# A change to a kernel

A Trainium2 kernel in raw Bass. Each change is traced through the code before it is run; then its result is given, and at the end why.

## The inputs

From the reference program:

~~~python
kernel_name = 'mk_xattn_ffn_d1_seqx_r4_cef4a8'
~~~

The reference program's inputs, by name, type and shape:

~~~text
x: float32 [16, 256, 512]
ctx_2048: float32 [16, 256, 512]
L0_xattn_Wq: float32 [256, 256]
L0_xattn_bq: float32 [256]
L0_xattn_Wk: float32 [256, 256]
L0_xattn_bk: float32 [256]
L0_xattn_Wv: float32 [256, 256]
L0_xattn_bv: float32 [256]
L0_xattn_Wo: float32 [256, 256]
L0_xattn_bo: float32 [256]
L0_ffn_A: float32 [8, 64, 512]
L0_ffn_B: float32 [8, 512, 64]
L0_ffn_Wr: float32 [8, 512]
L0_ffn_br: float32 [8]
~~~

## The kernel

This version passes the check below. Parts that the changes do not touch are left out, as marked.

~~~python
from contextlib import ExitStack
import concourse.bass as bass
from concourse import mybir
F32 = mybir.dt.float32
F32R = mybir.dt.float32r
ALU = mybir.AluOpType
ACT = mybir.ActivationFunctionType
X_AXIS = mybir.AxisListType.X
P = 128
BATCHES, C, T = 16, 256, 512
HEADS, KC = 16, 16
SCALE = float(KC) ** -0.5
E, R, D = 8, 64, 512
EPS = 1e-5
CH = C // P
DCH = D // P
QUADS = HEADS // 4
PIECES = T // P
STEPS = QUADS * PIECES
LAG = 6
UNITS = 4 * STEPS
SPLIT_ROWS = 96
FULL_ROWS = SPLIT_ROWS + 2
NORM = 14
QUAD_NORM = [0, 3, 7, 10]
ROUTE = 10
BLOCKS = T // 32
PADS_BEFORE = [0, 2, 4, 7, 10]
V_ROW = 3 * (KC + 1) + 32
BANK_TURNS = [
# ... lines 31 to 34 left out
FIRST_TILE_OUT = [(1, 1), (2, 0), (2, 1), (2, 3), (3, 0), (3, 1)]
SECOND_TILE_OUT = [(3, 3), (4, 0), (4, 1), (4, 3), (5, 0), (5, 1)]
Q0, K0, V0 = [(5, 3), (6, 0), (6, 1)], [(6, 3), (7, 0), (7, 1)], [(8, 3), (9, 0), (9, 1)]
Q1, K1, V1 = [(7, 3), (8, 0), (8, 1)], [(11, 3), (12, 0), (12, 1)], [(13, 0), (13, 1)]
TURN_MAX = [(4, 1), (8, 1), (12, 1)]
OUT0, OUT1 = [(9, 3), (10, 0), (10, 1)], [(10, 3), (11, 0), (11, 1)]
FIRST_FULL, LAST_FULL = 3, BATCHES - 3
class Iteration:
    def __init__(self, b, looped=False):
        self.b, self.looped = b, looped
    def live(self, offset):
        return self.looped or 0 <= self.b + offset < BATCHES
def counts(n):
    return not isinstance(n, int) or n > 0
def stand_alone(eng, sem):
    eng.sem_inc(sem, 1)
def run_iterations(eng, body):
    for b in range(-1, FIRST_FULL):
        body(Iteration(b))
    with eng.Fori(FIRST_FULL, LAST_FULL + 1) as b:
        body(Iteration(b, looped=True))
    for b in range(LAST_FULL + 1, BATCHES + 2):
        body(Iteration(b))
def xattn_experts(nc, x, ctx_in, wq_t, wk_t, wv_t, wo_t, bq, bk, bv, bo, a_t, b_t, wr_t, br, out):
    with ExitStack() as stack:
        def sb(name, shape, dt=F32):
            return stack.enter_context(nc.sbuf_tensor(name, shape, dt))
        def bank(name):
            return stack.enter_context(nc.psum_tensor(name, [P, 512], F32))
        def sem(name):
            return stack.enter_context(nc.semaphore(name))
        def split(name, shape):
            return sb(f"{name}_hi", shape, F32R), sb(f"{name}_lo", shape, F32R)
# ... lines 68 to 104 left out
        xn2_t_parts = hidden_t_parts = split("turned_rows", [P, CH, DCH, P])
        stats1 = sb("stats1", [P, CH, 6])
        mean_var1 = sb("mean_var1", [P, CH, 2])
        var_eps1 = sb("var_eps1", [P, CH])
        rstd1 = sb("rstd1", [P, CH])
# ... lines 110 to 180 left out
        y_done = sem("y_done")
        stats1_done = sem("stats1_done")
        var1_done = sem("var1_done")
        rstd1_done = sem("rstd1_done")
# ... lines 185 to 191 left out
        def heads_part(part, c):
            return xn_parts[part][:, 1, :] if c else heads0_parts[part][:, :]
        def quad_v(q):
            return v_ones[:, q, :, 0:4 * (KC + 1)].rearrange("p s (i k) -> p s i k", k=KC + 1)
# ... lines 196 to 212 left out
        def _(sp):
            def load_x(b):
                sp.dma_start(xn[:, :, :], x_view[b, :, :, :]).then_inc(x_in, 16)
            def load_ctx(b):
                sp.dma_start(ctx_raw[:, :, :], ctx_view[b, :, :, :]).then_inc(ctx_in_sem, 16)
# ... lines 218 to 227 left out
                def stack_part(to, part, places):
                    for n in places:
                        sp.dma_start(to[16 * n:16 * n + 16, heads, :].bitcast(F32),
                                     part[rows, c, :].bitcast(F32)).then_inc(stack_in[q], 16)
# ... lines 232 to 244 left out
            def stack_max(b, q):
                sp.wait_ge(max_lo_done, b * 4 + (q + 1))
                for n in range(2):
                    row = SPLIT_ROWS + n
                    to = q_stack[row:row + 1, 4 * q:4 * q + 4, :].rearrange("o h (s t) -> o (h s) t", t=P)
                    sp.dma_start(to.bitcast(F32), max_rows[:, n, :].bitcast(F32)).then_inc(max_rows_in[q], 16)
            def store(b, t):
                sp.wait_ge(y_done, b * 2 + (t + 1))
                stand_alone(sp, passed)
                sp.dma_start(out_view[b, :, t, :], y_out[:, t, :]).then_inc(out_stored[t], 16)
# ... lines 255 to 260 left out
            def iteration(it):
# ... lines 262 to 272 left out
                if it.live(-2):
                    store(b - 2, 1)
                if not it.looped and b == 1:
                    sp.wait_ge(weights_lo_done, len(first_splits))
                if it.live(-1):
# ... lines 278 to 296 left out
        def _(pool):
# ... lines 298 to 310 left out
            def set_zeros(to, q):
                nc.gpsimd.memset(to[0:SPLIT_ROWS, 4 * q:4 * q + 4, :].bitcast(F32), 0.0).then_inc(pads_set, 1)
            def set_ones(q):
                nc.gpsimd.memset(k_stack[SPLIT_ROWS:FULL_ROWS, 4 * q:4 * q + 4, :].bitcast(F32),
                                 1.0).then_inc(pads_set, 1)
            def set_pads(q):
                n = PADS_BEFORE[q]
                set_zeros(q_stack, q)
                pool.wait_ge(pads_set, n + 1)
                set_zeros(k_stack, q)
                pool.wait_ge(pads_set, n + 2)
                if q > 1:
                    set_ones(q)
                    pool.wait_ge(pads_set, n + 3)
# ... lines 325 to 327 left out
            def bias_v(b, q):
                pool.wait_ge(v_plain_done, b * 2 + 2)
                if counts(b * STEPS + (4 * q + 4 - STEPS)):
                    pool.wait_ge(pv_done, b * STEPS + (4 * q + 4 - STEPS))
                stand_alone(pool, passed)
                bias = bv_sb[:, 64 * q:64 * q + 64].rearrange("p (i k) -> p i k", k=KC)
                nc.gpsimd.tensor_tensor(
                    quad_v(q)[:, :, :, 0:KC], v_plain[:, :, 64 * q:64 * q + 64].rearrange("p s (i k) -> p s i k", k=KC),
                    bias.unsqueeze(1).to_broadcast([P, PIECES, 4, KC]), ALU.add).then_inc(v_ones_done, 1)
            def low_rest(raw, parts, c, need_sem, need, done):
                pool.wait_ge(need_sem, need)
                stand_alone(pool, passed)
                nc.gpsimd.tensor_tensor(parts[1][:, c, :], raw[:, c, :], parts[0][:, c, :],
                                        ALU.subtract).then_inc(done, 1)
            def heads_low(batch):
                pool.wait_ge(heads_hi_done, batch * 2 + 1)
                stand_alone(pool, passed)
                nc.gpsimd.tensor_tensor(heads_part(1, 0), heads_out[:, :], heads_part(0, 0),
                                        ALU.subtract).then_inc(heads_lo_done[0], 1)
            def split_ctx(batch):
                for c in range(CH):
                    low_rest(ctx_raw, ctx_parts, c, ctx_hi_done, batch * 2 + (c + 1), ctx_lo_done)
            def split_weights(splits, n):
                for (hi, lo), raw in splits:
                    pool.wait_ge(weights_hi_done, n + 1)
                    nc.gpsimd.tensor_tensor(lo[:, :, :], raw, hi[:, :, :], ALU.subtract).then_inc(weights_lo_done, 1)
                    n += 1
            def root(b, stats, mean_var, var_eps, rstd, stats_sem, need, var_sem, var_count, rstd_sem):
                pool.wait_ge(stats_sem, need)
                stand_alone(pool, passed)
                nc.gpsimd.tensor_scalar(var_eps, mean_var, EPS, None, ALU.add).then_inc(var_sem, 1)
                pool.wait_ge(var_sem, var_count)
                nc.gpsimd.tensor_tensor(rstd, var_eps, minus_half[:, 0:rstd.shape[1]],
                                        ALU.pow).then_inc(rstd_sem, 1)
# ... lines 362 to 376 left out
            def root1(batch):
                root(batch, stats1, mean_var1[:, :, 1], var_eps1[:, :], rstd1[:, :], stats1_done,
                     batch * 4 + 4, var1_done, batch + 1, rstd1_done)
            def iteration(it):
                b = it.b
                if not it.looped and b == 0:
                    first_iteration()
                    return
# ... lines 385 to 391 left out
                if it.live(-1):
                    heads_low(b - 1)
                if not it.looped and b == -1:
                    pool.wait_ge(rstd1_done, 1)
                    split_weights(first_splits, 0)
# ... lines 397 to 410 left out
        def _(act):
            def exps(batch, step, i):
                act.wait_ge(s2_ready, batch * UNITS + (4 * step + i + 1))
                if i == 0:
                    if counts(batch * STEPS + (step - 1)):
                        act.wait_ge(pv_done, batch * STEPS + (step - 1))
                nc.scalar.activation(probs[:, step % 2, i, :], s2_bank[i % 2][:, :], ACT.Exp,
                                     scale=SCALE).then_inc(exp_done, 1)
            def high_part(batch, name, hi, bias, chunk, n):
                act.wait_ge(qk_ready, batch * 4 + (n + 1))
                for q in (2 * chunk, 2 * chunk + 1):
                    if counts(batch * 96):
                        act.wait_ge(stack_in[q], batch * 96)
                nc.scalar.activation(hi[:, chunk, :], bank_of[name][:, :], ACT.Identity,
                                     bias=bias[:, chunk:chunk + 1]).then_inc(qk_hi_done, 1)
            def v_out(batch, half):
                act.wait_ge(v_ready, batch * 2 + (half + 1))
                if counts(batch * 4):
                    act.wait_ge(v_ones_done, batch * 4)
                nc.scalar.copy(v_plain[:, 2 * half:2 * half + 2, :].rearrange("p s c -> p (s c)"),
                               bank_of[f"v{half}"][:, :]).then_inc(v_plain_done, 1)
            def max_high(batch, q):
                act.wait_ge(max_turned, batch * 4 + (q + 1))
                if q:
                    act.wait_ge(max_rows_in[q - 1], batch * 32 + 32)
                else:
                    if counts(batch * 32):
                        act.wait_ge(max_rows_in[QUADS - 1], batch * 32)
                nc.scalar.copy(max_rows[:, 0, :], bank_of[f"max{q}"][0:4 * PIECES, 0:P]).then_inc(max_hi_done, 1)
            def x_turn(batch, t):
                act.wait_ge(x_turned, batch * 2 + (t + 1))
                if counts(batch * 2):
                    act.wait_ge(y_ready, batch * 2)
                nc.scalar.copy(xn2_t_parts[0][:, t, :, :].rearrange("p d r -> p (d r)"),
                               bank_of[f"x_turn{t}"][:, :]).then_inc(xn2_t_hi_done, 1)
            def hidden_turn(batch, t):
                act.wait_ge(hidden_turned, batch * 2 + (t + 1))
                act.wait_ge(hidden_ready, batch * 2 + 2)
                nc.scalar.copy(hidden_t_parts[0][:, t, :, :].rearrange("p d r -> p (d r)"),
                               bank_of[f"hidden_turn{t}"][:, :]).then_inc(hidden_t_hi_done, 1)
            def ctx_high(batch, c):
                act.wait_ge(ctx_in_sem, batch * 16 + 16)
                if counts(batch * 2):
                    act.wait_ge(v_ready, batch * 2)
                nc.scalar.copy(ctx_parts[0][:, c, :], ctx_raw[:, c, :]).then_inc(ctx_hi_done, 1)
            def xn_high(batch, c):
                act.wait_ge(xn_done, batch * 2 + (c + 1))
                if counts(batch * 4 - 1):
                    act.wait_ge(qk_ready, batch * 4 - 1)
                if counts(batch * 2 - 4):
                    act.wait_ge(out_ready, batch * 2 - 4)
                nc.scalar.copy(xn_parts[0][:, c, :], xn[:, c, :]).then_inc(xn_hi_done, 1)
            def heads_high(batch, c, last_use):
                act.wait_ge(norm_done, batch * NORM + (QUAD_NORM[2 * c + 1] + 4))
                if counts(batch * 2):
                    act.wait_ge(out_ready, batch * 2)
                if last_use:
                    act.wait_ge(qk_ready, batch * 4 + 11)
                nc.scalar.copy(heads_part(0, c), heads_out[:, :]).then_inc(heads_hi_done, 1)
            def split_weights(splits):
                for (hi, _), raw in splits:
                    nc.scalar.copy(hi[:, :, :], raw).then_inc(weights_hi_done, 1)
            def logits_out(batch):
                act.wait_ge(logits_ready, batch + 1)
                if counts(batch):
                    act.wait_ge(logit_turned, batch)
                nc.scalar.activation(logits_t[:, :], bank_of["logits"][0:E, 0:CH * P], ACT.Identity,
                                     bias=br_sb[:, 0:1]).then_inc(logits_t_done, 1)
            def logit_exp(batch):
                act.wait_ge(route_done, batch * ROUTE + 3)
                nc.scalar.activation(exp_logit[:, :, :], below_top[:, :, :], ACT.Exp).then_inc(exp_logit_done, 1)
            def iteration(it):
                b = it.b
                if not it.looped and b == 0:
                    act.wait_ge(later_weights_in, 16 * len(later_loads))
                    split_weights(later_splits)
                for s in range(STEPS):
                    for i in range(5):
# ... lines 489 to 507 left out
                        if it.live(1):
# ... lines 509 to 522 left out
                            if (s, i) == (13, 3):
                                v_out(b + 1, 1)
                        if not it.looped and b == 0 and (s, i) == (LAG, 0):
                            act.wait_ge(weights_lo_done, len(first_splits) + 3)
                        if i < 4 and s < LAG and it.live(-1):
                            exps(b - 1, s + STEPS - LAG, i)
                        if i < 4 and s >= LAG and it.live(0):
                            exps(b, s - LAG, i)
            act.wait_ge(first_weights_in, 16 * len(first_loads))
            split_weights(first_splits[:1])
            for c in range(CH):
                xn_high(0, c)
            split_weights(first_splits[1:2])
            for c in range(CH):
                ctx_high(0, c)
            split_weights(first_splits[2:])
            run_iterations(act, iteration)
        @block.vector
        def _(dve):
            def set_zeros(to):
                nc.vector.memset(to[0:SPLIT_ROWS, 0:4, :].bitcast(F32), 0.0).then_inc(first_zeros_set, 1)
            def row_max(batch, q, piece, i):
                dve.wait_ge(s1_ready, batch * UNITS + (16 * q + 4 * piece + i + 1))
                nc.vector.tensor_reduce(neg_max[:, q, i, piece:piece + 1], s1_bank[i % 2][:, :], X_AXIS, ALU.max,
                                        negate=True).then_inc(max_done, 1)
            def max_low(batch, q):
                dve.wait_ge(max_hi_done, batch * 4 + (q + 1))
                nc.vector.tensor_tensor(max_rows[:, 1, :], bank_of[f"max{q}"][0:4 * PIECES, 0:P], max_rows[:, 0, :],
                                        ALU.subtract).then_inc(max_lo_done, 1)
            def low_part(batch, name, hi, lo, bias, chunk, n):
                dve.wait_ge(qk_hi_done, batch * 4 + (n + 1))
                nc.vector.scalar_tensor_tensor(
                    out=lo[:, chunk, :], in0=bank_of[name][:, :], scalar=bias[:, chunk:chunk + 1],
                    in1=hi[:, chunk, :], op0=ALU.add, op1=ALU.subtract).then_inc(qk_lo_done, 1)
            def turn_quad(batch, q):
                first = batch * NORM + QUAD_NORM[q]
                if counts(first):
                    dve.wait_ge(norm_done, first)
                dve.wait_ge(pv_done, batch * STEPS + (4 * q + 4))
                nc.vector.transpose(turned[:, :, :].rearrange("p n k -> p (n k)"),
                                    pv_bank[:, :]).then_inc(norm_done, 1)
            def normalise(batch, q):
                first = batch * NORM + QUAD_NORM[q]
                dve.wait_ge(norm_done, first + 1)
                nc.vector.reciprocal(inv_sum[:, :, :], turned[:, :, KC:KC + 1]).then_inc(norm_done, 1)
                dve.wait_ge(norm_done, first + 2)
                half = slice(KC * (q % 2), KC * (q % 2) + KC)
                nc.vector.tensor_tensor(normed[:, :, half], turned[:, :, 0:KC],
                                        inv_sum[:, :, :].to_broadcast([P, BLOCKS, KC]),
                                        ALU.mult).then_inc(norm_done, 1)
            def turn_back(batch, q):
                dve.wait_ge(norm_done, batch * NORM + (QUAD_NORM[q] + 3))
                if q == 3:
                    dve.wait_ge(heads_lo_done[0], batch + 1)
                elif counts(batch):
                    dve.wait_ge(heads_lo_done[1], batch)
                nc.vector.transpose(heads_out[:, :],
                                    normed[:, :, :].rearrange("p n k -> p (n k)")).then_inc(norm_done, 1)
            def heads_low(batch):
                dve.wait_ge(heads_hi_done, batch * 2 + 2)
                nc.vector.tensor_tensor(heads_part(1, 1), heads_out[:, :], heads_part(0, 1),
                                        ALU.subtract).then_inc(heads_lo_done[1], 1)
            def low_rest(raw, parts, c, need_sem, need, done):
                dve.wait_ge(need_sem, need)
                nc.vector.tensor_tensor(parts[1][:, c, :], raw[:, c, :], parts[0][:, c, :],
                                        ALU.subtract).then_inc(done, 1)
            def turned_low(parts, name, t, need_sem, need, done):
                dve.wait_ge(need_sem, need)
                hi, lo = (part[:, t, :, :].rearrange("p d r -> p (d r)") for part in parts)
                nc.vector.tensor_tensor(lo, bank_of[f"{name}{t}"][:, :], hi, ALU.subtract).then_inc(done, 1)
            def statistics(c, source, stats, done):
                nc.vector.bn_stats(stats[:, c, :], source[:, c, :]).then_inc(done, 1)
            def mean_variance(batch, c, stats, mean_var, done):
                dve.wait_ge(done, batch * 4 + (2 * c + 1))
                stand_alone(dve, passed)
                nc.vector.bn_aggr(mean_var[:, c, :], stats[:, c, :]).then_inc(done, 1)
            def scale_rows(c, to, source, mean_var, rstd, done):
                nc.vector.tensor_scalar(to[:, c, :], source[:, c, :], mean_var[:, c, 0:1], rstd[:, c:c + 1],
                                        ALU.subtract, ALU.mult).then_inc(done, 1)
            def statistics1(batch, c):
                dve.wait_ge(x_in, batch * 16 + 16)
                statistics(c, xn, stats1, stats1_done)
            def layernorm1(batch, c):
                dve.wait_ge(rstd1_done, batch + 1)
                scale_rows(c, xn, xn, mean_var1, rstd1, xn_done)
            def residual(batch, c):
                dve.wait_ge(out_ready, batch * 2 + (c + 1))
                dve.wait_ge(x_again_in, batch * 16 + 16)
                nc.vector.scalar_tensor_tensor(
                    out=x2[:, c, :], in0=bank_of[f"out{c}"][:, :], scalar=bo_sb[:, c:c + 1],
                    in1=x2[:, c, :], op0=ALU.add, op1=ALU.add).then_inc(x2_done, 1)
            def statistics2(batch, c):
                dve.wait_ge(x2_done, batch * 2 + (c + 1))
                statistics(c, x2, stats2, stats2_done)
            def layernorm2(batch, c):
                dve.wait_ge(rstd2_done, batch * 2 + (c + 1))
                if counts(batch * 16):
                    dve.wait_ge(out_stored[c], batch * 16)
                scale_rows(c, xn2, x2, mean_var2, rstd2, xn2_done)
            def route_start(batch):
                n = batch * ROUTE
                wide = [P, CH, E]
                dve.wait_ge(logit_turned, batch + 1)
                nc.vector.tensor_copy(logit[:, :, :],
                                      bank_of["logit_turn"][:, 0:CH * E].rearrange("p (t e) -> p t e", t=CH)
                                      ).then_inc(route_done, 1)
                dve.wait_ge(route_done, n + 1)
                nc.vector.tensor_reduce(top[:, :, :], logit[:, :, :], X_AXIS, ALU.max).then_inc(route_done, 1)
                dve.wait_ge(route_done, n + 2)
                nc.vector.tensor_tensor(below_top[:, :, :], logit[:, :, :], top[:, :, :].to_broadcast(wide),
                                        ALU.subtract).then_inc(route_done, 1)
                nc.vector.tensor_tensor(is_top[:, :, :], logit[:, :, :], top[:, :, :].to_broadcast(wide),
                                        ALU.is_equal).then_inc(route_done, 1)
            def route_choice(batch):
                n = batch * ROUTE
                wide = [P, CH, E]
                dve.wait_ge(route_done, n + 4)
                nc.vector.tensor_tensor(top_rank[:, :, :], is_top[:, :, :], rank[:, :, :],
                                        ALU.mult).then_inc(route_done, 1)
                dve.wait_ge(route_done, n + 5)
                nc.vector.tensor_reduce(best_rank[:, :, :], top_rank[:, :, :], X_AXIS,
                                        ALU.max).then_inc(route_done, 1)
                dve.wait_ge(route_done, n + 6)
                nc.vector.tensor_tensor(chosen[:, :, :], top_rank[:, :, :], best_rank[:, :, :].to_broadcast(wide),
                                        ALU.is_equal).then_inc(route_done, 1)
            def route_gate(batch):
                n = batch * ROUTE
                wide = [P, CH, E]
                dve.wait_ge(exp_logit_done, batch + 1)
                nc.vector.tensor_reduce(exp_sum[:, :, :], exp_logit[:, :, :], X_AXIS,
                                        ALU.add).then_inc(route_done, 1)
                dve.wait_ge(route_done, n + 8)
                nc.vector.reciprocal(weight[:, :, :], exp_sum[:, :, :]).then_inc(route_done, 1)
                dve.wait_ge(route_done, n + 9)
                nc.vector.scalar_tensor_tensor(
                    out=gate[:, :, :], in0=chosen[:, :, :], scalar=1.0 / R, in1=weight[:, :, :].to_broadcast(wide),
                    op0=ALU.mult, op1=ALU.mult).then_inc(route_done, 1)
            def gate_hidden(batch, t):
                dve.wait_ge(route_done, batch * ROUTE + ROUTE)
                dve.wait_ge(hidden_ready, batch * 2 + (t + 1))
                nc.vector.tensor_tensor(
                    hidden[:, t, :].rearrange("p (e r) -> p e r", e=E),
                    bank_of[f"hidden{t}"][:, :].rearrange("p (e r) -> p e r", e=E),
                    gate[:, t, :].unsqueeze(2).to_broadcast([P, E, R]), ALU.mult).then_inc(hidden_done, 1)
            def result(batch, t):
                dve.wait_ge(y_ready, batch * 2 + (t + 1))
                nc.vector.tensor_tensor(y_out[:, t, :], bank_of[f"y{t}"][:, :], x2[:, t, :],
                                        ALU.add).then_inc(y_done, 1)
            def iteration(it):
                b = it.b
                if not it.looped and b == 0:
                    dve.wait_ge(later_weights_in, 16 * len(later_loads))
                for s in range(STEPS):
                    for i in range(4):
                        if it.live(0):
                            row_max(b, s // PIECES, s % PIECES, i)
                        if it.live(-2):
                            if (s, i) == (0, 0):
                                route_gate(b - 2)
                            if (s, i) == (0, 1):
                                gate_hidden(b - 2, 0)
                            if (s, i) == (0, 2):
                                gate_hidden(b - 2, 1)
                            if (s, i) in ((1, 1), (3, 0)):
                                turned_low(hidden_t_parts, "hidden_turn", s // 2, hidden_t_hi_done,
                                           b * 2 + (s // 2 - 3), hidden_t_lo_done)
                            if (s, i) in ((4, 0), (6, 0)):
                                result(b - 2, s // 2 - 2)
                        if it.live(-1):
                            if (s, i) in ((2, 3), (6, 3)):
                                turn_quad(b - 1, s // 4 + 2)
                            if (s, i) in ((1, 2), (5, 0), (7, 1)):
                                normalise(b - 1, {1: 1, 5: 2, 7: 3}[s])
                            if (s, i) == (0, 3):
                                max_low(b - 1, 3)
                            if (s, i) in ((2, 0), (8, 1)):
                                turn_back(b - 1, 1 if s == 2 else 3)
                            if (s, i) in ((11, 1), (12, 0)):
                                mean_variance(b - 1, s - 11, stats2, mean_var2, stats2_done)
                            if (s, i) == (9, 2):
                                heads_low(b - 1)
                            if (s, i) in ((10, 2), (11, 2)):
                                residual(b - 1, s - 10)
                            if (s, i) in ((11, 0), (11, 3)):
                                statistics2(b - 1, i // 3)
                            if (s, i) in ((12, 1), (13, 0)):
                                layernorm2(b - 1, s - 12)
                            if (s, i) in ((13, 1), (14, 1)):
                                turned_low(xn2_t_parts, "x_turn", s - 13, xn2_t_hi_done, b * 2 + (s - 14),
                                           xn2_t_lo_done)
                            if (s, i) == (15, 2):
                                route_start(b - 1)
                            if (s, i) == (15, 3):
                                route_choice(b - 1)
                        if it.live(0):
                            if (s, i) in ((4, 3), (8, 3), (12, 2)):
                                max_low(b, s // 4 - 1)
                            if (s, i) in ((10, 3), (14, 3)):
                                turn_quad(b, s // 4 - 2)
                            if (s, i) == (14, 0):
                                normalise(b, 0)
                        if it.live(1) and it.live(0):
                            if (s, i) in ((3, 2), (4, 1)):
                                layernorm1(b + 1, s - 3)
                        if it.live(2):
                            if (s, i) in ((14, 3), (15, 1)):
                                mean_variance(b + 2, s - 14, stats1, mean_var1, stats1_done)
                            if (s, i) in ((14, 2), (15, 0)):
                                statistics1(b + 2, s - 14)
                        if it.live(1):
                            if (s, i) == (7, 0):
                                low_part(b + 1, "q0", q_hi, q_lo, bq_sb, 0, 0)
                            if (s, i) == (7, 3):
                                low_part(b + 1, "k0", k_hi, k_lo, bk_sb, 0, 1)
                            if (s, i) == (9, 0):
                                low_part(b + 1, "q1", q_hi, q_lo, bq_sb, 1, 2)
                            if (s, i) == (13, 2):
                                low_part(b + 1, "k1", k_hi, k_lo, bk_sb, 1, 3)
            set_zeros(q_stack)
            for c in range(CH):
                statistics1(0, c)
                mean_variance(0, c, stats1, mean_var1, stats1_done)
            set_zeros(k_stack)
            for c in range(CH):
                layernorm1(0, c)
            for c in range(CH):
                low_rest(xn, xn_parts, c, xn_hi_done, c + 1, xn_lo_done)
            for c in range(CH):
                low_rest(ctx_raw, ctx_parts, c, ctx_hi_done, c + 1, ctx_lo_done)
            dve.wait_ge(first_weights_in, 16 * len(first_loads))
            dve.wait_ge(ident_set, 6)
            run_iterations(dve, iteration)
        @block.tensor
        def _(pe):
            def scores_for_max(batch, s, i):
                q, head, rows = s // PIECES, 4 * (s // PIECES) + i, slice(P * (s % PIECES), P * (s % PIECES) + P)
                if s % PIECES == 0 and i == 0:
                    pe.wait_ge(stack_in[q], batch * 96 + 96)
                if counts(batch * UNITS + (4 * s + i - 1)):
                    pe.wait_ge(max_done, batch * UNITS + (4 * s + i - 1))
                nc.tensor.matmul(s1_bank[i % 2][:, :], q_stack[0:SPLIT_ROWS, head, rows],
                                 k_stack[0:SPLIT_ROWS, head, :], start=True, stop=True).then_inc(s1_ready, 1)
            def scores_less_max(batch, s, i):
                q, head, rows = s // PIECES, 4 * (s // PIECES) + i, slice(P * (s % PIECES), P * (s % PIECES) + P)
                if s % PIECES == 0 and i == 0:
                    pe.wait_ge(max_rows_in[q], batch * 32 + 32)
                if counts(batch * UNITS + (4 * s + i - 1)):
                    pe.wait_ge(exp_done, batch * UNITS + (4 * s + i - 1))
                nc.tensor.matmul(s2_bank[i % 2][:, :], k_stack[0:FULL_ROWS, head, rows],
                                 q_stack[0:FULL_ROWS, head, :], start=True, stop=True).then_inc(s2_ready, 1)
            def probs_times_v(batch, s):
                q, piece = s // PIECES, s % PIECES
                if piece == 0:
                    pe.wait_ge(v_ones_done, batch * 4 + (q + 1))
                    last = QUAD_NORM[q - 1] if q else QUAD_NORM[QUADS - 1] - NORM
                    if counts(batch * NORM + (last + 1)):
                        pe.wait_ge(norm_done, batch * NORM + (last + 1))
                pe.wait_ge(exp_done, batch * UNITS + (4 * s + 4))
                for i in range(4):
                    v_at = (KC + 1) * i
                    last = nc.tensor.matmul(pv_bank[32 * i:32 * i + 32, :], v_ones[:, q, piece, v_at:v_at + 32],
                                            probs[:, s % 2, i, :], start=piece == 0, stop=piece == PIECES - 1)
                last.then_inc(pv_done, 1)
            def products(chunks):
                return [(part, other, chunk) for part, other in ((0, 0), (0, 1), (1, 0)) for chunk in range(chunks)]
            def project(name, weights, source, c, n):
                part, w_part, kc = products(CH)[n]
                return nc.tensor.matmul(bank_of[name][:, :], weights[w_part][:, kc, P * c:P * c + P],
                                        source[part][:, kc, :], start=n == 0, stop=n == len(products(CH)) - 1)
            def query(it, c, share):
                b = it.b
                if share == 0:
                    if c == 1:
                        pe.wait_ge(qk_lo_done, b * 4 + 5)
                    elif it.live(-2):
                        pe.wait_ge(y_done, b * 2 - 3)
                    elif it.live(0):
                        pe.wait_ge(qk_lo_done, b * 4 + 4)
                    pe.wait_ge(xn_hi_done, b * 2 + 4)
                    if not it.looped and b == -1:
                        pe.wait_ge(weights_lo_done, 1)
                for n in range(2 * share, 2 * share + 2):
                    if n >= 4:
                        pe.wait_ge(xn_lo_done, b * 2 + (n - 1))
                    last = project(f"q{c}", wq_parts, xn_parts, c, n)
                if share == 2:
                    last.then_inc(qk_ready, 1)
            def key(it, c, share):
                b = it.b
                if share == 0:
                    if c == 1:
                        pe.wait_ge(qk_lo_done, b * 4 + 7)
                    elif it.live(-2):
                        pe.wait_ge(y_done, b * 2 - 2)
                    elif it.live(-1):
                        pe.wait_ge(max_lo_done, b * 4)
                    elif it.live(0):
                        pe.wait_ge(v_plain_done, b * 2 + 1)
                    pe.wait_ge(ctx_lo_done, b * 2 + 4)
                    if not it.looped and b == -1:
                        pe.wait_ge(weights_lo_done, 2)
                for n in range(2 * share, 2 * share + 2):
                    last = project(f"k{c}", wk_parts, ctx_parts, c, n)
                if share == 2:
                    last.then_inc(qk_ready, 1)
            def value(it, half, share, shares):
                b = it.b
                if share == 0:
                    if half == 0:
                        pe.wait_ge(qk_lo_done, b * 4 + 6)
                    elif it.live(0):
                        pe.wait_ge(max_lo_done, b * 4 + 3)
                if not it.looped and b == -1:
                    pe.wait_ge(weights_lo_done, 3)
                each = [(n, *product) for n in range(2) for product in products(CH)]
                for m in range(len(each) // shares * share, len(each) // shares * (share + 1)):
                    n, part, w_part, kc = each[m]
                    rows = slice(P * (2 * half + n), P * (2 * half + n) + P)
                    last = nc.tensor.matmul(bank_of[f"v{half}"][:, C * n:C * n + C], ctx_parts[part][:, kc, rows],
                                            wv_parts[w_part][:, kc, :], start=m % 6 == 0, stop=m % 6 == 5)
                if share == shares - 1:
                    last.then_inc(v_ready, 1)
            def output(it, c, share):
                b = it.b
                if share == 0:
                    if c == 0 and it.live(0):
                        pe.wait_ge(max_lo_done, b * 4 + 2)
                    elif c == 1 and it.live(1):
                        pe.wait_ge(v_plain_done, b * 2 + 3)
                    elif c == 1 and it.live(-2):
                        pe.wait_ge(y_done, b * 2 - 2)
                for n in range(2 * share, 2 * share + 2):
                    kc = n // 3
                    part, w_part = ((0, 0), (0, 1), (1, 0))[n % 3]
                    if c == 0 and n % 3 == 0:
                        pe.wait_ge(heads_hi_done, b * 2 + (kc - 1))
                    if c == 0 and n % 3 == 2:
                        pe.wait_ge(heads_lo_done[kc], b)
                    last = nc.tensor.matmul(bank_of[f"out{c}"][:, :], wo_parts[w_part][:, kc, P * c:P * c + P],
                                            heads_part(part, kc), start=n == 0, stop=n == 5)
                if share == 2:
                    last.then_inc(out_ready, 1)
            def turn_max(it, off, q):
                b = it.b
                if q == 3 and it.live(-2):
                    pe.wait_ge(route_done, b * ROUTE + (1 - 2 * ROUTE))
                elif q == 3:
                    pe.wait_ge(v_plain_done, b * 2 + 1)
                elif q == 0 and it.live(-2):
                    pe.wait_ge(hidden_t_lo_done, b * 2 - 2)
                elif q == 0:
                    pe.wait_ge(v_plain_done, b * 2 + 2)
                elif q == 1:
                    pe.wait_ge(max_lo_done, b * 4 + 1)
                elif it.live(-1):
                    pe.wait_ge(x2_done, b * 2 - 1)
                else:
                    pe.wait_ge(max_lo_done, b * 4 + 2)
                pe.wait_ge(max_done, (b + off) * UNITS + (16 * q + 16))
                nc.tensor.matmul(bank_of[f"max{q}"][0:4 * PIECES, 0:P],
                                 neg_max[:, q, :, :].rearrange("p h s -> p (h s)"),
                                 ident[:, :], start=True, stop=True).then_inc(max_turned, 1)
            def turn_x(batch, t):
                if t == 0:
                    pe.wait_ge(x2_done, batch * 2 + 2)
                else:
                    pe.wait_ge(xn2_t_lo_done, batch * 2 + 1)
                pe.wait_ge(xn2_done, batch * 2 + (t + 1))
                for d in range(DCH):
                    last = nc.tensor.transpose(bank_of[f"x_turn{t}"][:, P * d:P * d + P],
                                               xn2[:, t, P * d:P * d + P], ident[:, :])
                last.then_inc(x_turned, 1)
            def router(it, half):
                if half == 0:
                    if it.live(1):
                        pe.wait_ge(qk_lo_done, it.b * 4 + 8)
                    pe.wait_ge(xn2_t_hi_done, it.b * 2)
                else:
                    pe.wait_ge(xn2_t_lo_done, it.b * 2)
                for n in range(6 * half, 6 * half + 6):
                    part, w_part, d = products(DCH)[n]
                    last = nc.tensor.matmul(bank_of["logits"][0:E, 0:CH * P], wr_parts[w_part][:, d, :],
                                            xn2_t_parts[part][:, :, d, :], start=n == 0, stop=n == 11)
                if half == 1:
                    last.then_inc(logits_ready, 1)
            def turn_logits(batch):
                pe.wait_ge(logits_t_done, batch + 1)
                stand_alone(pe, passed)
                for t in range(CH):
                    last = nc.tensor.transpose(bank_of["logit_turn"][:, E * t:E * t + E],
                                               logits_t[:, P * t:P * t + P], ident[0:E, 0:E])
                last.then_inc(logit_turned, 1)
            def expert_in(it, batch, t, unit):
                if unit == 0:
                    if t == 0 and it.live(1):
                        pe.wait_ge(v_plain_done, it.b * 2 + 4)
                    elif t == 0 and it.live(0):
                        pe.wait_ge(max_lo_done, it.b * 4 + 3)
                    pe.wait_ge(xn2_t_hi_done, batch * 2 + (t + 1))
                for n in range(3 * unit, 3 * unit + 3):
                    if n == 2 * DCH:
                        pe.wait_ge(xn2_t_lo_done, batch * 2 + (t + 1))
                    part, a_part, d = products(DCH)[n]
                    last = nc.tensor.matmul(bank_of[f"hidden{t}"][:, :], xn2_t_parts[part][:, t, d, :],
                                            a_parts[a_part][:, d, :], start=n == 0, stop=n == 11)
                if unit == 3:
                    last.then_inc(hidden_ready, 1)
            def turn_hidden(batch, t):
                if t == 1:
                    pe.wait_ge(hidden_t_lo_done, batch * 2 + 1)
                pe.wait_ge(hidden_done, batch * 2 + (t + 1))
                for d in range(DCH):
                    last = nc.tensor.transpose(bank_of[f"hidden_turn{t}"][:, P * d:P * d + P],
                                               hidden[:, t, P * d:P * d + P], ident[:, :])
                last.then_inc(hidden_turned, 1)
# ... lines 938 to 1002 left out
            def iteration(it):
                b = it.b
                if not it.looped and b == 1:
                    pe.wait_ge(weights_lo_done, len(first_splits) + len(later_splits))
                for s in range(STEPS):
# ... lines 1008 to 1023 left out
def kernel(**inputs):
# ... lines 1025 to 1029 left out
    def columns(w):
        return w.reshape(w.shape[0], -1, P).transpose(2, 1, 0)
    def by_quad(w):
        return w.reshape(QUADS, 4, KC, -1).transpose(0, 2, 1, 3).reshape(HEADS * KC, -1)
    def chunks(v):
        return v.reshape(CH, P).transpose(1, 0)
# ... lines 1036 to 1048 left out
    args = [nc.dram_tensor(name, v.shape, mybir.dt.from_np(v.dtype), kind="ExternalInput").ap()
            for name, v in arrays.items()]
    args.append(nc.dram_tensor("out_dram", (BATCHES, C, T), F32, kind="ExternalOutput").ap())
# ... lines 1052 to 1055 left out
~~~

## The check

Each version is built for the chip and then run in the instruction-level simulator with its race detector on. The run must end, and the outputs must be finite and agree with the reference within bounds. A version can fail by a data race, a semaphore race, a deadlock, NaN or inf, wrong values, a read of memory that it has not written, or a refusal by the build. The simulator fills memory that was never written with NaN and refuses most reads of bytes that still belong to an earlier tile. The race detector takes semaphore waits and drains, with what follows from them, as order. Queue order serves between TensorE's matmuls and transposes, except in the row-tile case below; on another engine it does not order a compute instruction's write after an earlier compute instruction's read, whatever the distance. It also counts as data races, when nothing orders them, two engines on one PSUM bank and 32-partition quadrant, reads included; two matmuls from different row tiles of one tiling mode into one bank and quadrant; and two Pool instructions in which different Q7 cores both read or both write the same 16 partitions, the cores being counted from each operand's start partition. A wait on an engine's compute instruction covers its earlier compute instructions. Most reads of SBUF or PSUM bytes last written under another tensor's name are refused, padding included.

## Change 1, to the kernel above

~~~diff
--- before.py
+++ after.py
@@ -724,7 +724,12 @@
                         if it.live(1) and it.live(0):
                             if (s, i) in ((3, 2), (4, 1)):
                                 layernorm1(b + 1, s - 3)
-                        if it.live(2):
+                        if not it.looped and b == 0:
+                            if s in (1, 3) and i == 1:
+                                statistics1(1, s // 2)
+                            if s in (1, 3) and i == 3:
+                                mean_variance(1, s // 2, stats1, mean_var1, stats1_done)
+                        if it.live(0) and it.live(2):
                             if (s, i) in ((14, 3), (15, 1)):
                                 mean_variance(b + 2, s - 14, stats1, mean_var1, stats1_done)
                             if (s, i) in ((14, 2), (15, 0)):
~~~

### Trace

1. The diff, in order.
   - Added block, `if not it.looped and b == 0:`: at (1,1) and (3,1) it calls `statistics1(1, s // 2)`, and at (1,3) and (3,3) `mean_variance(1, s // 2, ...)`. It touches `xn`, `stats1`, `mean_var1`, `x_in`, `stats1_done` and `passed`.
   - Altered guard, `it.live(2)` to `it.live(0) and it.live(2)`: this governs the calls at (14,2), (14,3), (15,0) and (15,1).

2. Which batches get statistics now?
   - At b = -1, `live(0)` tests 0 <= -1 and is false, so batch 1's old calls are gone.
   - At b = 0 the new block makes them for batch 1, and the old block still makes batch 2's at s = 14 and 15.
   - A looped iteration, say b = 7, has both tests true and serves batch 9. At b = 13 batch 15 is served; at b = 14 `live(2)` is false.
   - Every batch is served once, with `s // 2` giving c = 0 at s = 1 and c = 1 at s = 3. Coverage is intact.

3. Do the waits inside the moved calls have matching counts?
   - The prologue runs `statistics1(0, c)` and `mean_variance(0, c)` for two chunks, four increments, so `stats1_done` is 4.
   - At (1,1) `statistics1(1, 0)` raises it to 5. At (1,3) `mean_variance` waits for 1*4 + 1 = 5, is met, and raises it to 6.
   - At (3,1) `statistics1(1, 1)` raises it to 7. `mean_variance(1, 1)` needs 7 and would raise it to 8, but stands at (3,3).
   - `statistics1` also waits for `x_in` at 32; the issue of `load_x(1)` lies in left-out Sync lines. The counts within the block agree.

4. Are the new positions safe for the small buffers?
   - `stats1` is rewritten at (1,1) after batch 0's `bn_aggr` read it. The prologue's `layernorm1(0, c)` waited for `rstd1_done` at 1, and Pool posts that only after `stats1_done` reached 4, so those reads had finished.
   - `mean_var1` is rewritten at (1,3) after `layernorm1(0, c)` read it. The prologue's `low_rest` waits for `xn_hi_done`, which follows `xn_done` through `xn_high`. That orders the reads first.
   - Operands and shapes are those of the old calls. No race is found here.

5. What consumes batch 1's statistics in iteration 0?
   - The preceding block calls `layernorm1(b + 1, s - 3)` at (3,2) and (4,1). With b = 0, `live(1)` and `live(0)` hold, so `layernorm1(1, 0)` is at (3,2).
   - Its first line is `dve.wait_ge(rstd1_done, batch + 1)`, a wait for 2.
   - The order on the Vector queue is thus: `statistics1(1, 1)` at (3,1), wait for `rstd1_done` >= 2 at (3,2), `mean_variance(1, 1)` at (3,3).

6. Can `rstd1_done` reach 2 before (3,3) issues?
   - `root1(batch)` calls `root` with `need` equal to `batch * 4 + 4`. For batch 1 that is `pool.wait_ge(stats_sem, 8)`.
   - Only after that wait come `var_eps1` and the `ALU.pow` instruction that increments `rstd1_done`, once for both chunks; there is no root per chunk.
   - `stats1_done` stands at 7 when Vector stops at (3,2). The eighth increment belongs to `bn_aggr` of `mean_variance(1, 1)`, one slot later in the same stream.
   - The Trainium skill states that VectorE's queue is strict FIFO, so a later `bn_aggr` cannot pass the blocked wait.
   - The cycle closes: Vector waits for `rstd1_done` = 2, Pool waits for `stats1_done` = 8, and the missing increment is behind Vector's wait.

7. Could an unseen line break the cycle?
   - The call place of `root1(1)` is in left-out Pool lines (`iteration`, `first_iteration`). Wherever it stands, its printed body waits for 8.
   - If Pool calls it in iteration -1, as the old order suggests, Pool stalls sooner and withholds its later work too; that only brings the standstill forward.
   - The printed Vector callers of `statistics` with `stats1_done` are all counted above; `statistics2` uses `stats2_done`.

8. Would the old order have met this wait? Formerly all four increments for batch 1 were issued at s = 14 and 15 of iteration -1, before iteration 0 began. The count was 8 well ahead of (3,2), so the move itself makes the cycle.

9. Weighing. Coverage, counts inside the block and buffer reuse hold up. The one fault is certain on every schedule: chunk 1's `bn_aggr` is queued behind the `layernorm1(1, 0)` that depends on it through Pool. The forecast is a standstill no later than iteration 0, slot (3,2), before any output can be compared.

Verdict before the run: it deadlocks (chance of passing: 2 in 100).

### Result

The version deadlocked.

~~~text
DeadlockException: Deadlock detected!
simulate(): machine quiescent with 9 timeline(s) still parked — deadlock:
  Core 0: DVE waits for PL, PL waits for DVE.
  The program has branches, so an instruction said to be still to come may never run.
  Core 0: DVE is stuck at I-2639 (TensorScalarPtr, kernel.py:600): rstd1_done (Sem160) is 1 and must be >= 2. PL I-732 (TensorTensor, kernel.py:360) would add 1, but comes 2 instructions after I-729, where PL is stuck; 4 more instructions would add to it.
  Core 0: PL is stuck at I-729 (EventSemaphore, just before kernel.py:358): stats1_done (Sem158) is 7 and must be >= 8. DVE I-2644 (BNStatsAggregate, kernel.py:598) would add 1, but comes 3 instructions after I-2639, where DVE is stuck; 16 more instructions would add to it.
  Core 0: ACT is stuck at I-1075 (EventSemaphore, just before kernel.py:462): xn_done (Sem161) is 2 and must be >= 3. DVE I-2639 (TensorScalarPtr, kernel.py:600) would add 1, but DVE is stuck at it; 9 more instructions would add to it.
  Core 0: SP is stuck at I-122 (DMACopy, kernel.py:250): max_lo_done (Sem142) is 0 and must be >= 1. DVE I-2656 (TensorTensor, kernel.py:550) would add 1, but comes 9 instructions after I-2639, where DVE is stuck; 23 more instructions would add to it.
  Core 0: PE is stuck at I-4463 (Matmult, kernel.py:768): max_done (Sem129) is 15 and must be >= 16. DVE
~~~

## Trying a fix

Step 6 found this cycle. The DVE line has `rstd1_done` at 1, needing 2, at kernel.py:600. The PL line has `stats1_done` at 7, needing 8. The missing `bn_aggr` stands at (3,3); the repair tried here issues it before `layernorm1(1, 0)` at (3,2).

~~~diff
--- before.py
+++ after.py
@@ -726,7 +726,7 @@
                                 layernorm1(b + 1, s - 3)
                         if not it.looped and b == 0:
-                            if s in (1, 3) and i == 1:
+                            if s in (1, 2) and i == 1:
                                 statistics1(1, s // 2)
-                            if s in (1, 3) and i == 3:
+                            if s in (1, 2) and i == 3:
                                 mean_variance(1, s // 2, stats1, mean_var1, stats1_done)
                         if it.live(0) and it.live(2):
~~~

Chunk 1 now has its statistics at (2,1) and its `bn_aggr` at (2,3), so `stats1_done` reaches 8 before (3,2); `s // 2` still gives 0 and 1. The failing run passed both slots with Pool parked, so Vector can reach them. Batch 1's counts keep their order. The remaining risk is a left-out Pool or Sync line that relied on the earlier statistics, or a race that the deadlock hid. Chance of passing: 92 in 100.

The patched version passed the check.

The run confirms that aggregating chunk 1 at (2,3) ends the standstill and that nothing hidden behind it fails; it was not run on a chip. The patch cures the fault and gives up only chunk 1's slots at s = 3; batch 1's statistics stay in iteration 0. The forecast's "with Pool parked" is not shown: the message gives where Pool ended, not when it stopped.

## Why change 1 failed

The rule is that a wait must not stand ahead, in its own stream, of an instruction its increment depends on. The code gives the dependence, through `root` on Pool, and the Trainium skill states that VectorE's queue is strict FIFO. Before the change the iteration boundary kept the order. A chip would hang as well: the skill's page on hangs lists an unsatisfiable set of semaphore waits as a cause. Not run on a chip.

The trace in hindsight. The forecast of the trace was right, and step 6 decided it. Step 7 left open where in the left-out Pool lines `root1(1)` is called; the message does not name that place, but Pool stands at the wait in `root`, so no unseen line broke the cycle. Step 9's "no later than" slot (3,2) resolves to that slot itself, since `row_max` through (3,2) gives 4*3 + 3 = 15 and `max_done` is 15. The patched version passed with the same calls one s earlier for chunk 1.

To carry over. When work or a wait is moved within one engine's stream, check that every increment of that stream which another engine's result needs, for all chunks, stands before the stream's first wait for that result.
